# A change to a kernel

A Trainium2 kernel in raw Bass. Each change is traced through the code before it is run; then its result is given, and at the end why.

## The inputs

From the reference program:

~~~python
kernel_name = 'mk_adj_resnorm_d1_adj_512_245d84'
_drawn_inputs = setup_inputs
def setup_inputs(seed: int = 0):
    np.random.seed(seed)
    _w = jnp.asarray
    def _rec_inputs():
        import jax
        import jax.numpy as jnp
        _gk = jax.random.key(seed)
        x = -0.0005963 + 1.001 * jax.random.normal(jax.random.fold_in(_gk, 1), (6144, 512), jnp.float32)
        _a = jax.random.bernoulli(jax.random.fold_in(_gk, 2), 0.00130208, (6144, 6144))
        _a = jnp.logical_or(_a, jnp.swapaxes(_a, -1, -2))
        _a = jnp.logical_or(_a, jnp.eye(6144, dtype=bool))
        adj = _a.astype(jnp.int32)
        return x, adj
    x, adj = _rec_inputs()
    def _L0_gnn_setup():
        import jax, jax.numpy as jnp
        import numpy as np
        N = 6144
        IN_F = 512
        H = 8
        DH = 64
        ALPHA = 0.2
        NEG = -1000000000.0
        key = jax.random.key(seed)
        k1, k2, k3, k4, k5 = jax.random.split(key, 5)
        x = jax.random.normal(k1, (N, IN_F), dtype=jnp.float32)
        adj = jax.random.randint(k2, (N, N), 0, 2, dtype=jnp.int32)
        W = jax.random.normal(k3, (H * DH, IN_F), dtype=jnp.float32) * (2.0 / (IN_F + H * DH)) ** 0.5
        b = jnp.zeros((H * DH,), dtype=jnp.float32)
        aw = jax.random.normal(k4, (H, DH, 2), dtype=jnp.float32) * (2.0 / (DH + 2)) ** 0.5
        return {'x': x, 'adj': adj, 'W': W, 'b': b, 'aw': aw}
    _L0_gnn_all = _L0_gnn_setup()
    _L0_gnn_in = {k: v for k, v in _L0_gnn_all.items() if k in ('W', 'b', 'aw', )}
    del _L0_gnn_all
    return {
        "x": x,
        "adj": adj,
        "L0_gnn_W": _L0_gnn_in["W"],
        "L0_gnn_b": _L0_gnn_in["b"],
        "L0_gnn_aw": _L0_gnn_in["aw"],
    }
def setup_inputs(seed=0):
    import zlib
    import numpy as np
    out = dict(_drawn_inputs(seed))
    spreads = {'L0_gnn_b': (0.0, 0.1)}
    factors = {}
    for name, (base, spread) in spreads.items():
        noise = np.random.default_rng([zlib.crc32(name.encode()), seed]).standard_normal(out[name].shape)
        drawn = base * np.exp(spread * noise) if base else spread * noise
        out[name] = jnp.asarray(drawn.astype(out[name].dtype))
    for name, factor in factors.items():
        out[name] = (out[name] * factor).astype(out[name].dtype)
    return out
~~~

## The kernel

This version passes the check below. Parts that the changes do not touch are left out, as marked.

~~~python
from contextlib import ExitStack
import concourse.bass as bass
from concourse import mybir
N, F_IN, HEADS, DH = 6144, 512, 8, 64
F_OUT = HEADS * DH
P = 128
TILES = N // P
KB = F_IN // P
CHUNK = 1024
CHUNKS = N // CHUNK
CT = CHUNK // P
COL = DH + 1
PAIR = 2 * COL
PER_BANK = 512 // PAIR
BANKS = -(-CT // PER_BANK)
GROUP = 16
# ... lines 17 to 24 stand in the diff
MASKS = TILES // (HEADS - 2)
MASKS_FIRST = TILES // HEADS
# ... lines 27 to 34 stand in the diff
ALPHA, EPS = 0.2, 1e-5
WORD_SCALE = 2.0 ** 22
# ... lines 37 to 39 left out
def slot_count(i, slot, slots):
    return (i - slot) * (16 // slots) + 16
def at(tensor, *index):
    keys = tuple(bass.ds(i, 1) if not isinstance(i, slice) else i for i in index)
# ... lines 44 to 48 left out
def project_block(nc, ctx, t, keep):
    dt, ALU, ACT, AX = mybir.dt, mybir.AluOpType, mybir.ActivationFunctionType, mybir.AxisListType
    f32, f16 = dt.float32, dt.float16
    def sb(name, shape, d=f32):
        return ctx.enter_context(nc.sbuf_tensor(name, shape, d))
    def sem(name):
        return ctx.enter_context(nc.semaphore(name))
    w_t = sb("w_t", [P, KB, F_OUT])
    bias_row = sb("bias_row", [P, F_OUT])
# ... lines 58 to 69 stand in the diff
    lead = sb("lead", [P, 2, TILES * HEADS])
    g = sb("g", [P, TILES, HEADS])
    s_word = sb("s_word", [P, TILES * HEADS])
    s_rows = sb("s_rows", [P, 3, P])
    att_row = sb("att_row", [P, 2, F_OUT])
# ... lines 75 to 80 stand in the diff
    consts_set, ident_set = sem("consts_set"), sem("ident_set")
    projected, h_out, h_maxed = sem("projected"), sem("h_out"), sem("h_maxed")
# ... lines 83 to 88 stand in the diff
    h_first_out, h_stored = sem("h_first_out"), [sem(f"h_stored{k}") for k in range(2)]
    rows_turned, rows_out, rows_stored = sem("rows_turned"), sem("rows_out"), sem("rows_stored")
    y_set, hi_set, lo_set = sem("y_set"), sem("hi_set"), sem("lo_set")
    raw0_loaded = [sem(f"raw0_loaded{k}") for k in range(RAW)]
    mask0_set, step_set = sem("mask0_set"), sem("step_set")
    x_tiles = t["x_t"].rearrange("(kb k) (t j) -> t k kb j", k=P, j=P)
    adj_tiles = t["adj_t"].rearrange("(t j) i -> t j i", j=P)
# ... lines 96 to 101 stand in the diff
        @block.sync
        def _(sp):
# ... lines 104 to 108 left out
            sp.dma_start(bias_row[:, :], t["b"].broadcast_to([P, F_OUT])).then_inc(rows_loaded, 16)
            sp.dma_start(att_row[:, :, :].rearrange("p w f -> p (w f)"), t["att"].broadcast_to([P, 2 * F_OUT])).then_inc(rows_loaded, 16)
            with sp.Fori(1, TILES // XS) as n:
                for k in range(XS):
                    sp.wait_ge(projected, n * XS + (k + 1 - XS))
                    sp.dma_start(x_t[:, k, :, :], x_tiles[bass.ds(n * XS + k, 1)].rearrange("o k kb j -> (o k) kb j")
# ... lines 115 to 118 left out
            sp.dma_start(keep["s_sb"][:, 0, :], t["s_rows"].rearrange("(f t) j -> f (t j)", t=CT)[0:1, :].broadcast_to([P, CHUNK])
# ... lines 120 to 122 left out
        def _(pool):
            nc.gpsimd.memset(keep["step"][:, :], -HALF_STEP).then_inc(step_set, 1)
            nc.gpsimd.memset(ident[:, :], 0.0).then_inc(consts_set, 1)
            pool.wait_ge(consts_set, 1)
            nc.gpsimd.affine_select(out=ident[:, :], in_=ident[:, :], compare_op=ALU.not_equal, fill=1.0,
                                    base=0, pattern=[[-1, P]], channel_multiplier=1).then_inc(ident_set, 1)
            pool.wait_ge(rows_loaded, 32)
            def multiply(i, k, used):
# ... lines 131 to 146 stand in the diff
                act.dma_start(keep["raw"][:, k, :], adj_tiles[bass.ds(i, 1), :, 0:CHUNK].rearrange("o j i -> (o j) i")
                              ).then_inc(raw0_loaded[k], 16)
            def mask0_of(i):
                tile = keep["mask"][0][:, i, :]
                return tile.bitcast(dt.float8e4) if i in POOL_TILES else tile
            def make_masks(g, reload):
                for k in range(GROUP):
                    i = g * GROUP + k
                    act.wait_ge(raw0_loaded[k % RAW], slot_count(i, k % RAW, RAW))
                    nc.scalar.activation(mask0_of(i),
                                         keep["raw"][:, k % RAW, :], ACT.Sigmoid, bias=keep["step"][:, 0:1], scale=2 * HALF_STEP, saturate=False).then_inc(mask0_set, 1)
                    if reload or k + RAW < GROUP:
                        act.wait_ge(mask0_set, i + 1)
                        load_raw(i + RAW, k % RAW)
# ... lines 161 to 168 stand in the diff
            for n in range(GROUPS - 1):
                make_masks(n, True)
# ... lines 171 to 179 left out
            nc.scalar.activation(s_rows[:, :, :], ps_w[:, 0:3 * P].rearrange("p (a j) -> p a j", a=3), ACT.Copy
                                 ).then_inc(rows_out, 1)
            for half in HALVES:
                act.wait_ge(y_set, half + 1)
                nc.scalar.activation(vals[:, 0, tiles_of(half), 0:COL], h_first[:, tiles_of(half), :], ACT.Copy).then_inc(hi_set, 1)
            for k in range(2):
                act.wait_ge(h_stored[k], 16 * (TILES // STORE_T // 2))
        @block.vector
        def _(dve):
            def take(i, k, used):
                dve.wait_ge(projected, i + 1)
                if k % STORE_T == 0 and not isinstance(used, int):
# ... lines 192 to 200 stand in the diff
                nc.vector.tensor_reduce(at(score, i, slice(None)), product[:, k % 2, :, :].rearrange("p w (h d) -> p (w h) d", h=HEADS),
                                        AX.X, ALU.add).then_inc(scores_set, 1)
            dve.wait_ge(rows_loaded, 32)
            take(0, 0, 0)
            for k in range(1, 2 * STORE_T):
                take(k, k, 0)
                add_up(k - 1, k - 1)
            with dve.Fori(1, TILES // (2 * STORE_T)) as n:
                for k in range(2 * STORE_T):
                    take(n * 2 * STORE_T + k, k, n)
                    add_up(n * 2 * STORE_T + (k - 1), k - 1)
            add_up(TILES - 1, TILES - 1)
            dve.wait_ge(scores_set, TILES)
            dve.wait_ge(h_maxed, TILES)
# ... lines 215 to 220 stand in the diff
                                    u_view.rearrange("p (c t) h -> p c t h", c=CHUNKS),
                                    v_max.unsqueeze(1).unsqueeze(1).broadcast_to([P, CHUNKS, CT, HEADS]), ALU.add
                                    ).then_inc(scale_set, 1)
            nc.vector.tensor_tensor(arg[:, 1, :].rearrange("p (t h) -> p t h", h=HEADS), v_view,
                                    v_max.unsqueeze(1).broadcast_to([P, TILES, HEADS]), ALU.subtract).then_inc(args_set, 1)
            nc.vector.tensor_scalar(h_bound[:, :], all_max[:, HEADS:HEADS + 1], TINY, None, ALU.max).then_inc(scale_set, 1)
            dve.wait_ge(scale_set, 2)
            nc.vector.tensor_scalar(arg[:, 0, :], lead[:, 0, :], 0.0, None, ALU.max).then_inc(args_set, 1)
            nc.vector.reciprocal(keep["inv_bound"][:, :], h_bound[:, :]).then_inc(scale_set, 1)
            nc.vector.tensor_copy(h_first[:, :, DH], h_bound[:, 0:1].broadcast_to([P, TILES])).then_inc(bound_placed, 1)
            dve.wait_ge(scale_set, 3)
            nc.vector.tensor_scalar(h_scale[:, :], keep["inv_bound"][:, :], PART_SCALE, None, ALU.mult).then_inc(scale_set, 1)
            dve.wait_ge(exps_set, 3)
            dve.wait_ge(scale_set, 4)
            words = (s_word, keep["r_word"])
# ... lines 236 to 241 stand in the diff
                for out in (lead[:, a, :], words[a][:, :]):
                    nc.vector.tensor_scalar(out.bitcast(dt.int32), arg[:, a, :].bitcast(dt.int32), HALF, None,
                                            ALU.bitwise_and).then_inc(leads_set, 1)
            dve.wait_ge(leads_set, 4)
            for a in range(2):
                nc.vector.tensor_tensor(expo[:, a, :], arg[:, a, :], lead[:, a, :], ALU.subtract).then_inc(words_set, 1)
            dve.wait_ge(words_set, 4)
            for a in range(2):
                low = words[a][:, :].bitcast(f16).rearrange("p (n two) -> p n two", two=2)[:, :, 0]
                nc.vector.tensor_scalar(low, expo[:, a, :], LEAST_REST, None, ALU.max).then_inc(words_set, 1)
# ... lines 252 to 258 stand in the diff
                own = h_first[:, tiles_of(half), :]
                nc.vector.tensor_tensor(own, own, scaled_g[:, tiles_of(half), 0].unsqueeze(2).broadcast_to([P, TILES // 2, COL]),
                                        ALU.mult).then_inc(y_set, 1)
            for half in HALVES:
                dve.wait_ge(hi_set, half + 1)
                nc.vector.tensor_tensor(vals[:, 0, tiles_of(half), COL:PAIR], h_first[:, tiles_of(half), :],
                                        vals[:, 0, tiles_of(half), 0:COL], ALU.subtract).then_inc(lo_set, 1)
        @block.tensor
        def _(pe):
            def project(i, k, used):
                pe.wait_ge(x_loaded[k], slot_count(i, k, XS))
                if used:
                    pe.wait_ge(h_out, i - 1)
                for kb in range(KB):
                    if isinstance(i, int) and i == 0:
                        pe.wait_ge(w_loaded[kb], 16)
                    last = nc.tensor.matmul(ps_h[k % 2][:, :], x_t[:, k, kb, :], w_t[:, kb, :], start=kb == 0, stop=kb == KB - 1)
                last.then_inc(projected, 1)
            for k in range(XS):
                project(k, k, k >= 2)
# ... lines 279 to 286 stand in the diff
def attend_block(nc, ctx, t, keep):
    dt, ALU, ACT = mybir.dt, mybir.AluOpType, mybir.ActivationFunctionType
    f32, f16, bf16 = dt.float32, dt.float16, dt.bfloat16
    def sb(name, shape, d=f32):
        return ctx.enter_context(nc.sbuf_tensor(name, shape, d))
    def sem(name):
        return ctx.enter_context(nc.semaphore(name))
    mask = (keep["mask"][0], mask_bytes(sb, "odd"))
    def mask_of(odd, k):
        tile = mask[odd][:, k, :]
        return tile if k in DVE_TILES else tile.bitcast(dt.float8e4)
    raw, step, r_word, neg_r_word = keep["raw"], keep["step"], keep["r_word"], keep["neg_r_word"]
# ... lines 299 to 306 stand in the diff
    den = sb("den", [P, CT])
    inv = sb("inv", [P, CT])
    res = sb("res", [P, CT, F_OUT])
    moments = sb("moments", [P, CT, 6])
    spread = sb("spread", [P, CT, 2])
    std = sb("std", [P, CT])
    rstd = sb("rstd", [P, CT])
    shift = sb("shift", [P, CT])
    eps = sb("eps", [P, 1])
    s_ps = [ctx.enter_context(nc.psum_tensor(f"s_ps{k}", [P, CHUNK], f32)) for k in range(2)]
    acc = [ctx.enter_context(nc.psum_tensor(f"acc{k}", [P, 512], f32)) for k in range(BANKS)]
    def halves(k):
        return (word[:, k, :].bitcast(bf16).rearrange("p (n two) -> p n two", two=2)[:, :, 1],
                word[:, k, :].bitcast(f16).rearrange("p (n two) -> p n two", two=2)[:, :, 0])
    tiles_done = sem("tiles_done")
    banks_done = sem("banks_done")
    dve_words = sem("dve_words")
# ... lines 324 to 329 stand in the diff
    raw_loaded = [sem(f"raw_loaded{k}") for k in range(RAW)]
    masks_made = sem("masks_made")
# ... lines 332 to 339 left out
    sp_waited, pool_waited = sem("sp_waited2"), sem("pool_waited")
    act_waited, dve_waited = sem("act_waited"), sem("dve_waited")
    moments_set, spreads_set = sem("moments_set"), sem("spreads_set")
# ... lines 343 to 355 stand in the diff
    frames = CHUNKS * HEADS
    POOL_NORM = 3
    def first_chunk(c):
        return isinstance(c, int) and c == 0
    def splits_next(c, h):
        return first_chunk(c) and not (isinstance(h, int) and h == HEADS - 1)
    def masks_in(c, h):
        if first_chunk(c):
# ... lines 364 to 367 left out
    def mask_tile(c, h, k):
        return h * MASKS_FIRST + k if first_chunk(c) else (h - 1) * MASKS + k
    def over_frames(engine, frame, first_head_done, chunk_done, heads_unrolled=False):
        def chunk(c, odd, first, last):
# ... lines 372 to 387 left out
    with nc.Block() as block:
        @block.sync
        def _(sp):
            def load_s(f, slot):
                sp.dma_start(s_sb[:, slot, :], s_frames[bass.ds(f, 1), :].broadcast_to([P, CHUNK])).then_inc(s_loaded[slot], 16)
            def load_values(head, slot):
                sp.dma_start(vals[:, slot, :, :], t["values"][bass.ds(head, 1)].rearrange("o p t c -> (o p) t c")
                             ).then_inc(vals_loaded, 16)
            def store_values(head, slot):
                sp.dma_start(t["values"][bass.ds(head, 1)].rearrange("o p t c -> (o p) t c"), vals[:, slot, :, :]
                             ).then_inc(vals_stored[slot], 16)
            def load_raw(c, h, k):
                j = mask_tile(c, h, k)
                sp.wait_ge(masks_made, c * TILES + j + 1)
                sp.dma_start(raw[:, k % RAW, :],
                             adj_tiles[bass.ds(j, 1), :, bass.ds((c + 1) * CHUNK, CHUNK)]
                             .rearrange("o j i -> (o j) i")).then_inc(raw_loaded[k % RAW], 16)
            def frame(c, h, f, odd, h_odd, follows, last):
                splits = splits_next(c, h)
                masks = masks_in(c, h)
                for k in range(min(masks, RAW)):
                    load_raw(c, h, k)
# ... lines 410 to 415 stand in the diff
                    if not splits:
                        sp.wait_ge(tiles_done, f * TILES + RING)
                        sp.sem_inc(sp_waited, 1)
                        if first_chunk(c):
                            for k in range(2):
                                sp.wait_ge(vals_stored[k], 16 * HEADS // 2)
                        sp.wait_ge(vals_loaded, (f + 1) * 16)
                        load_values(0 if isinstance(h, int) and h == HEADS - 1 else h + 1, 1 - h_odd)
                if splits:
# ... lines 425 to 434 stand in the diff
                else:
                    for k in range(RAW, masks):
                        load_raw(c, h, k)
            def store(c):
                sp.wait_ge(normed, (c + 1) * (CT - POOL_NORM))
                sp.sem_inc(sp_waited, 1)
                sp.wait_ge(pool_normed, (c + 1) * POOL_NORM)
                sp.dma_start(out_chunks[bass.ds(c, 1)].rearrange("o i t f -> (o i) t f"), res[:, :, :]).then_inc(stored, 16)
            def first_head_done(c, follows):
                if follows:
                    store(c - 1)
                    sp.wait_ge(stored, c * 16)
                sp.dma_start(res[:, :, :], x_chunks[bass.ds(c, 1)].rearrange("o i t f -> (o i) t f")).then_inc(res_loaded, 16)
            sp.sem_inc(s_loaded[0], 16)
            sp.sem_inc(vals_loaded, 16)
# ... lines 450 to 453 left out
        def _(act):
            act.sem_inc(s_placed, 1)
            act.sem_inc(masks_made, RAW)
            act.sem_inc(sums_out, BANKS)
            def place(f, slot):
                act.wait_ge(s_loaded[slot], slot_count(f, slot, 2))
                nc.scalar.activation(s_ps[slot][:, :], s_sb[:, slot, :], ACT.Copy).then_inc(s_placed, 1)
            def make_mask(c, h, odd, k):
                j = mask_tile(c, h, k)
                act.wait_ge(raw_loaded[k % RAW], slot_count(c * TILES + j, k % RAW, RAW))
                act.sem_inc(act_waited, 1)
                nc.scalar.activation(mask_of(1 - odd, j), raw[:, k % RAW, :], ACT.Sigmoid,
                                     bias=step[:, 0:1], scale=2 * HALF_STEP, saturate=False).then_inc(masks_made, 1)
            def unmasked(f, h, h_odd, a):
                k = POOL_TILES[a]
                out = word[:, k % RING, :]
                at_r = bass.ds(h * TILES + k, 1)
                act.wait_ge(tiles_done, f * TILES + (k + 1))
# ... lines 472 to 477 stand in the diff
                    if b < BANKS - 1:
                        act.wait_ge(banks_done, f * (BANKS - 1) + (b + 1))
                    else:
                        act.wait_ge(tiles_done, (f + 1) * TILES + RING)
                    n = min(PER_BANK, CT - b * PER_BANK)
                    nc.scalar.activation(sums[:, b * PER_BANK:b * PER_BANK + n, :],
                                         acc[b][:, 0:n * PAIR].rearrange("p (t c) -> p t c", t=n), ACT.Copy
                                         ).then_inc(sums_out, 1)
            def deviate(c):
                act.wait_ge(spreads_set, (c + 1) * CT)
                nc.scalar.activation(std[:, :], spread[:, :, 1], ACT.Sqrt, bias=eps[:, 0:1]).then_inc(stds_set, 1)
            def norm_out(c, tiles):
                act.wait_ge(shifts_set, c + 1)
                for k in tiles:
                    nc.scalar.activation(res[:, k, :], res[:, k, :], ACT.Identity, bias=shift[:, k:k + 1],
# ... lines 493 to 504 stand in the diff
                        if follows:
# ... lines 506 to 524 stand in the diff
                take_sums(frames - 1)
                deviate(CHUNKS - 1)
                norm_out(CHUNKS - 1, range(CT - POOL_NORM))
            act.wait_ge(eps_set, 1)
            place(0, 0)
            over_frames(act, frame, lambda c, follows: None, chunk_done, heads_unrolled=True)
# ... lines 531 to 541 stand in the diff
                nc.vector.reciprocal(inv[:, :], den[:, :]).then_inc(invs_set, 1)
            def take_moments(k):
                nc.vector.bn_stats(moments[:, k, :], res[:, k, :]).then_inc(moments_set, 1)
            def gather_moments(c, k):
                dve.wait_ge(moments_set, c * CT + (k + 1))
                dve.sem_inc(dve_waited, 1)
                nc.vector.bn_aggr(spread[:, k, :], moments[:, k, :]).then_inc(spreads_set, 1)
            def invert_std(c):
# ... lines 550 to 552 left out
                nc.vector.scalar_tensor_tensor(out=shift[:, :], in0=spread[:, :, 0], scalar=-1.0, in1=rstd[:, :],
                                               op0=ALU.mult, op1=ALU.mult).then_inc(shifts_set, 1)
            def frame(c, h, f, odd, h_odd, follows, last):
                first_head = isinstance(h, int) and h == 0
                norm = first_head and follows
                if first_head:
                    dve.wait_ge(masks_made, c * TILES + RAW)
# ... lines 560 to 566 stand in the diff
                        dve.wait_ge(heads_added, f + 1)
                    if norm and 0 <= k - MOMENTS_AT < CT:
# ... lines 569 to 575 stand in the diff
                dve.wait_ge(heads_added, frames + 1)
                for k in range(CT):
# ... lines 578 to 580 left out
                gather_moments(CHUNKS - 1, CT - 1)
                invert_std(CHUNKS - 1)
            over_frames(dve, frame, lambda c, follows: None, chunk_done)
# ... lines 584 to 596 stand in the diff
                tile = word[:, k % RING, :]
# ... lines 598 to 607 stand in the diff
                q = p // 2
# ... lines 609 to 615 stand in the diff
                nc.gpsimd.tensor_tensor(num, sums[:, :, 0:COL], sums[:, :, COL:PAIR], ALU.add).then_inc(summed, 1)
                pool.wait_ge(summed, f + 1)
                pool.sem_inc(pool_waited, 1)
                nc.gpsimd.tensor_scalar(den[:, :], num[:, :, DH], TINY, keep["inv_bound"][:, 0:1], ALU.max, ALU.mult
                                        ).then_inc(dens_set, 1)
            def add_head(f, c, h):
                pool.wait_ge(invs_set, f + 1)
                nc.gpsimd.tensor_tensor(head_out, head_out, inv[:, :].unsqueeze(2).broadcast_to([P, CT, DH]), ALU.mult
                                        ).then_inc(heads_out, 1)
                pool.wait_ge(heads_out, f + 2)
                pool.wait_ge(res_loaded, c * 16 + 16)
                cols = res[:, :, bass.ds(h * DH, DH)]
                nc.gpsimd.tensor_tensor(cols, cols, head_out, ALU.add).then_inc(heads_added, 1)
            def norm_out(c, tiles):
                pool.wait_ge(shifts_set, c + 1)
                pool.sem_inc(pool_waited, 1)
                for k in tiles:
                    nc.gpsimd.tensor_scalar(res[:, k, :], res[:, k, :], rstd[:, k:k + 1], shift[:, k:k + 1],
                                            ALU.mult, ALU.add).then_inc(pool_normed, 1)
            def frame(c, h, f, odd, h_odd, follows, last):
                first_head = isinstance(h, int) and h == 0
                norm = first_head and follows
                splits = splits_next(c, h)
                if first_head:
# ... lines 640 to 656 stand in the diff
                add_parts(frames - 1)
                add_head(frames - 1, CHUNKS - 1, HEADS - 1)
                norm_out(CHUNKS - 1, range(CT - POOL_NORM, CT))
            over_frames(pool, frame, lambda c, follows: None, chunk_done)
        @block.tensor
        def _(pe):
            pe.sem_inc(tiles_done, RING)
# ... lines 664 to 670 stand in the diff
            def multiply(h_odd, g, k, b):
                first = isinstance(g, int) and g == 0 and k == 0
                hi, lo = halves(k)
                v = at(vals, h_odd, g * SPAN + k, slice(None))
                for i in range(b * PER_BANK, min((b + 1) * PER_BANK, CT)):
                    place = i % PER_BANK
                    out = acc[b][:, place * PAIR:(place + 1) * PAIR]
# ... lines 678 to 681 left out
            def by_tile(f, h_odd, g, ks):
                for k in ks:
                    wait_word(f, g, k)
                    for b in range(BANKS):
                        last = multiply(h_odd, g, k, b)
                    last.then_inc(tiles_done, 1)
            def by_bank(f, h_odd, g, ks):
                for b in range(BANKS):
                    if g == 0:
                        pe.wait_ge(sums_out, f * BANKS + (b + 1))
                    for k in ks:
                        if b == 0:
                            wait_word(f, g, k)
                        last = multiply(h_odd, g, k, b)
                        if b == BANKS - 1:
                            last.then_inc(tiles_done, 1)
                    if g == SPANS - 1 and b < BANKS - 1:
                        last.then_inc(banks_done, 1)
            with pe.Fori(0, frames) as f:
                h_odd = f & 1
                pe.wait_ge(vals_loaded, (f + 1) * 16)
                by_bank(f, h_odd, 0, range(EDGE))
                by_tile(f, h_odd, 0, range(EDGE, SPAN))
                with pe.Fori(1, SPANS - 1) as g:
                    by_tile(f, h_odd, g, range(SPAN))
                by_tile(f, h_odd, SPANS - 1, range(SPAN - EDGE))
                by_bank(f, h_odd, SPANS - 1, range(SPAN - EDGE, SPAN))
def build(nc, t):
# ... lines 710 to 716 stand in the diff
        keep = {
            "mask": (mask_bytes(sb, "even"),),
            "raw": sb("raw", [P, RAW, CHUNK], dt.int32),
            "step": sb("step", [P, 1], dt.float32),
            "r_word": sb("r_word", [P, HEADS * TILES], dt.float32),
            "neg_r_word": sb("neg_r_word", [P, HEADS * TILES], dt.float32),
# ... lines 723 to 728 stand in the diff
        with ExitStack() as first:
            project_block(nc, first, t, keep)
        with ExitStack() as second:
            attend_block(nc, second, t, keep)
def kernel(x, adj, L0_gnn_W, L0_gnn_b, L0_gnn_aw):
# ... lines 734 to 737 left out
    att = np.ascontiguousarray(aw.transpose(2, 0, 1)).reshape(1, 2 * F_OUT)
# ... lines 739 to 741 left out
    t = {n: nc.dram_tensor(f"{n}_dram", a.shape, mybir.dt.from_np(a.dtype), kind="ExternalInput").ap()
# ... lines 743 to 747 left out
~~~

## The check

Each version is built for the chip and then run in the instruction-level simulator with its race detector on. The run must end, and the outputs must be finite and agree with the reference within bounds. A version can fail by a data race, a semaphore race, a deadlock, NaN or inf, wrong values, a read of memory that it has not written, or a refusal by the build. The simulator fills memory that was never written with NaN and refuses most reads of bytes that still belong to an earlier tile.

## Change 1, to the kernel above

~~~diff
--- before.py
+++ after.py
@@ -17,8 +17,10 @@
 GROUPS = TILES // GROUP
 SPAN = 12
 SPANS = TILES // SPAN
-POOL_TILES = (2, 6, 10, 14, 17, 23, 26, 29, 35, 38, 41, 47)
-DVE_TILES = tuple(k for k in range(TILES) if k not in POOL_TILES)
+POOL_TILES = (2, 6, 10, 14, 18, 22, 26, 30, 34, 38, 43, 46)
+SWING = 40
+SWING_AFTER = 9
+DVE_TILES = tuple(k for k in range(TILES) if k != SWING and k not in POOL_TILES)
 POOL_FRAME, DVE_FRAME = len(POOL_TILES), len(DVE_TILES)
 RING = 12
 EDGE = 3
@@ -27,8 +29,9 @@
 PIECE = 6
 PIECES = TILES // PIECE
 LEADS_FROM = 4
+MASKS_FROM = 2
 INVERT_AT = 16
-MOMENTS_AT = 26
+MOMENTS_AT = 21
 STORE_T = 4
 HALF_STEP = 100.0
 RAW = 2
@@ -58,12 +61,14 @@
     ident = sb("ident", [P, P])
     XS = 4
     x_t = sb("x_t", [P, XS, KB, P])
-    h = sb("h", [P, 2 * STORE_T, F_OUT])
+    h = sb("h", [P, 2, HEADS, STORE_T, DH])
     h_first = sb("h_first", [P, TILES, COL])
     score = sb("score", [P, TILES, 2 * HEADS])
     h_max = sb("h_max", [P, TILES])
     part_max = sb("part_max", [P, HEADS + 1])
     all_max = sb("all_max", [P, HEADS + 1])
+    top = sb("top", [HEADS + 1, 1])
+    den_vals = sb("den_vals", [P, HEADS, TILES])
     h_scale = sb("h_scale", [P, 1])
     arg = sb("arg", [P, 2, TILES * HEADS])
     expo = sb("expo", [P, 2, TILES * HEADS])
@@ -75,6 +80,7 @@
     product = sb("product", [P, 2, 2, F_OUT])
     h_bound, scaled_g, vals = keep["h_bound"], keep["scaled_g"], keep["vals"]
     ps_h = [ctx.enter_context(nc.psum_tensor(f"ps_h{k}", [P, F_OUT], f32)) for k in range(2)]
+    ps_r = [ctx.enter_context(nc.psum_tensor(f"ps_r{k}", [P, 512], f32)) for k in range(2)]
     ps_w = ctx.enter_context(nc.psum_tensor("ps_w", [P, 512], f32))
     w_loaded = [sem(f"w_loaded{kb}") for kb in range(KB)]
     rows_loaded, x_loaded = sem("rows_loaded"), [sem(f"x_loaded{k}") for k in range(XS)]
@@ -83,6 +89,8 @@
     products_set, scores_set = sem("products_set"), sem("scores_set")
     s0_loaded = sem("s0_loaded")
     maxed, reduced, scale_set = sem("maxed"), sem("reduced"), sem("scale_set")
+    parts_turned, tops_set, tops_spread = sem("parts_turned"), sem("tops_set"), sem("tops_spread")
+    den_vals_set, den_leads_set, den_rests_set = sem("den_vals_set"), sem("den_leads_set"), sem("den_rests_set")
     args_set, exps_set, words_set = sem("args_set"), sem("exps_set"), sem("words_set")
     sp_waited = sem("sp_waited")
     leads_set, g_set, bound_placed = sem("leads_set"), sem("g_set"), sem("bound_placed")
@@ -96,6 +104,8 @@
     u_view = score[:, :, 0:HEADS]
     v_view = score[:, :, HEADS:2 * HEADS]
     HALVES = range(2)
+    def h_of(k):
+        return h[:, k // STORE_T, :, k % STORE_T, :]
     def tiles_of(half):
         return slice(half * TILES // 2, (half + 1) * TILES // 2)
     with nc.Block() as block:
@@ -131,16 +141,14 @@
                 pool.wait_ge(h_out, i + 1)
                 if used:
                     pool.wait_ge(scores_set, i - 1)
-                nc.gpsimd.tensor_tensor(product[:, k % 2, :, :], h[:, k, :].unsqueeze(1).broadcast_to([P, 2, F_OUT]),
-                                        att_row[:, :, :], ALU.mult).then_inc(products_set, 1)
+                nc.gpsimd.tensor_tensor(product[:, k % 2, :, :].rearrange("p w (h d) -> p w h d", h=HEADS),
+                                        h_of(k).unsqueeze(1).broadcast_to([P, 2, HEADS, DH]),
+                                        att_row[:, :, :].rearrange("p w (h d) -> p w h d", h=HEADS), ALU.mult).then_inc(products_set, 1)
             for k in range(2 * STORE_T):
                 multiply(k, k, k >= 2)
             with pool.Fori(1, TILES // (2 * STORE_T)) as n:
                 for k in range(2 * STORE_T):
                     multiply(n * 2 * STORE_T + k, k, True)
-            pool.wait_ge(maxed, 2)
-            nc.gpsimd.partition_all_reduce(all_max[:, :], part_max[:, :], P, bass.bass_isa.ReduceOp.max
-                                           ).then_inc(reduced, 1)
         @block.scalar
         def _(act):
             def load_raw(i, k):
@@ -161,8 +169,8 @@
                     if k % STORE_T == STORE_T - 1:
                         m = k // STORE_T
                         act.wait_ge(h_out, i + 1)
-                        act.dma_start(t["h"][:, bass.ds(g * (GROUP // STORE_T) + m, 1)].rearrange("p o t f -> p (o t) f"),
-                                      h[:, m % 2 * STORE_T:(m % 2 + 1) * STORE_T, :]).then_inc(h_stored[m % 2], 16)
+                        act.dma_start(t["h"][:, :, i + 1 - STORE_T:i + 1, :].rearrange("h p t d -> p h (t d)"),
+                                      h[:, m % 2, :, :, :].rearrange("p h t d -> p h (t d)")).then_inc(h_stored[m % 2], 16)
             act.wait_ge(step_set, 1)
             for k in range(RAW):
                 load_raw(k, k)
@@ -192,9 +200,10 @@
                     dve.wait_ge(h_stored[k // STORE_T], used * 16)
                 nc.vector.tensor_tensor(at(h_first, i, slice(0, DH)), ps_h[k % 2][:, 0:DH], bias_row[:, 0:DH], ALU.add
                                         ).then_inc(h_first_out, 1)
-                nc.vector.tensor_tensor(h[:, k, :], ps_h[k % 2][:, :], bias_row[:, :], ALU.add).then_inc(h_out, 1)
+                nc.vector.tensor_tensor(h_of(k), ps_h[k % 2][:, :].rearrange("p (h d) -> p h d", h=HEADS),
+                                        bias_row[:, :].rearrange("p (h d) -> p h d", h=HEADS), ALU.add).then_inc(h_out, 1)
                 dve.wait_ge(h_out, i + 1)
-                nc.vector.tensor_reduce(h_max[:, bass.ds(i, 1)], h[:, k, :], AX.X, ALU.max,
+                nc.vector.tensor_reduce(h_max[:, bass.ds(i, 1)], h_of(k), AX.XY, ALU.max,
                                         apply_absolute_value=True).then_inc(h_maxed, 1)
             def add_up(i, k):
                 dve.wait_ge(products_set, i + 1)
@@ -215,6 +224,10 @@
             nc.vector.tensor_reduce(part_max[:, 0:HEADS], v_view.rearrange("p t h -> p h t"), AX.X, ALU.max
                                     ).then_inc(maxed, 1)
             nc.vector.tensor_reduce(part_max[:, HEADS:HEADS + 1], h_max[:, :], AX.X, ALU.max).then_inc(maxed, 1)
+            dve.wait_ge(parts_turned, 1)
+            nc.vector.tensor_reduce(top[:, :], ps_r[0][0:HEADS + 1, 0:P], AX.X, ALU.max).then_inc(tops_set, 1)
+            dve.wait_ge(tops_spread, 1)
+            nc.vector.tensor_copy(all_max[:, :], ps_r[1][:, 0:HEADS + 1]).then_inc(reduced, 1)
             dve.wait_ge(reduced, 1)
             v_max = all_max[:, 0:HEADS]
             nc.vector.tensor_tensor(lead[:, 0, :].rearrange("p (c h t) -> p c t h", c=CHUNKS, h=HEADS),
@@ -236,6 +249,11 @@
             for a in range(2):
                 nc.vector.tensor_scalar(arg[:, a, :], expo[:, a, :], WORD_SCALE, None, ALU.mult).then_inc(words_set, 1)
             nc.vector.tensor_scalar(scaled_g[:, :, :], g[:, :, :], h_scale[:, 0:1], None, ALU.mult).then_inc(g_set, 1)
+            dve.wait_ge(g_set, 1)
+            nc.vector.tensor_scalar(den_vals[:, :, :], scaled_g[:, :, :].rearrange("p t h -> p h t"), h_bound[:, 0:1], None, ALU.mult
+                                    ).then_inc(den_vals_set, 1)
+            dve.wait_ge(den_vals_set, 1)
+            nc.vector.tensor_copy(keep["dens"][:, :, :, 0], den_vals[:, :, :]).then_inc(den_leads_set, 1)
             dve.wait_ge(words_set, 2)
             HALF = -65536
             for a in range(2):
@@ -252,7 +270,9 @@
             dve.wait_ge(words_set, 6)
             nc.vector.tensor_scalar(keep["neg_r_word"][:, :], keep["r_word"][:, :], -1.0, None, ALU.mult
                                     ).then_inc(words_set, 1)
-            dve.wait_ge(g_set, 1)
+            dve.wait_ge(den_leads_set, 1)
+            nc.vector.tensor_tensor(keep["dens"][:, :, :, 1], den_vals[:, :, :], keep["dens"][:, :, :, 0], ALU.subtract
+                                    ).then_inc(den_rests_set, 1)
             dve.wait_ge(bound_placed, 1)
             dve.wait_ge(h_first_out, TILES)
             for half in HALVES:
@@ -279,8 +299,13 @@
             with pe.Fori(1, TILES // XS) as n:
                 for k in range(XS):
                     project(n * XS + k, k, True)
+            pe.wait_ge(ident_set, 1)
+            pe.wait_ge(maxed, 2)
+            nc.tensor.transpose(ps_r[0][0:HEADS + 1, 0:P], part_max[:, :], ident[:, :]).then_inc(parts_turned, 1)
+            pe.wait_ge(tops_set, 1)
+            nc.tensor.transpose(ps_r[1][:, 0:HEADS + 1], top[:, 0:1].broadcast_to([HEADS + 1, P]), ident[0:HEADS + 1, 0:HEADS + 1]
+                                ).then_inc(tops_spread, 1)
             pe.wait_ge(words_set, 6)
-            pe.wait_ge(ident_set, 1)
             for a in range(3):
                 last = nc.tensor.transpose(ps_w[:, a * P:(a + 1) * P], s_word[:, a * P:(a + 1) * P], ident[:, :])
             last.then_inc(rows_turned, 1)
@@ -299,8 +324,8 @@
     s_sb = keep["s_sb"]
     word = sb("word", [P, RING, CHUNK])
     vals = keep["vals"]
-    h_piece = sb("h_piece", [P, 2, 2 * PIECE, COL])
-    y = sb("y_piece", [P, 2, PIECE, COL])
+    h_piece = sb("h_piece", [P, 2, 2 * PIECE, DH])
+    y = sb("y_piece", [P, 2, PIECE, DH])
     sums = sb("sums", [P, CT, PAIR])
     num = sums[:, :, 0:COL]
     head_out = sums[:, :, 0:DH]
@@ -324,6 +349,9 @@
     excess_set = sem("excess_set")
     maxed = sem("maxed")
     pool_words = sem("pool_words")
+    swing_excess = sem("swing_excess")
+    swing_maxed = sem("swing_maxed")
+    swing_words = sem("swing_words")
     s_loaded = [sem(f"s_loaded{k}") for k in range(2)]
     s_placed = sem("s_placed")
     vals_loaded = sem("vals_loaded")
@@ -343,13 +371,12 @@
     stds_set, rstds_set, shifts_set = sem("stds_set"), sem("rstds_set"), sem("shifts_set")
     normed, pool_normed = sem("normed"), sem("pool_normed")
     pieces_loaded = [sem(f"pieces_loaded{k}") for k in range(2)]
-    bound_set = sem("bound_set")
+    dens_placed = sem("dens_placed")
     pieces_scaled = sem("pieces_scaled")
     leads_split, rests_split = sem("leads_split"), sem("rests_split")
     vals_stored = [sem(f"vals_stored{k}") for k in range(2)]
     stored = sem("stored")
     adj_tiles = t["adj_t"].rearrange("(t j) i -> t j i", j=P)
-    pieces = t["h"].rearrange("p m t f -> p (m t) f")
     s_frames = t["s_rows"].rearrange("(f t) j -> f (t j)", t=CT)
     x_chunks = t["x"].rearrange("(c t i) f -> c i t f", t=CT, i=P)
     out_chunks = t["out"].rearrange("(c t i) f -> c i t f", t=CT, i=P)
@@ -410,6 +437,8 @@
                 if not last:
                     sp.wait_ge(pool_words, f * POOL_FRAME + 1)
                     sp.sem_inc(sp_waited, 1)
+                    sp.wait_ge(swing_words, f + 1)
+                    sp.sem_inc(sp_waited, 1)
                     sp.wait_ge(s_placed, f + 1)
                     sp.sem_inc(sp_waited, 1)
                     load_s(f + 1, 1 - h_odd)
@@ -425,10 +454,13 @@
                     for q in range(PIECES // 2):
                         if q or not (isinstance(f, int) and f == 0):
                             sp.wait_ge(pieces_scaled, f * PIECES + 2 * q)
-                        sp.dma_start(h_piece[:, q % 2, :, 0:DH], pieces[:, q * 2 * PIECE:(q + 1) * 2 * PIECE, bass.ds((h + 1) * DH, DH)]
+                        sp.dma_start(h_piece[:, q % 2, :, :].rearrange("p t d -> p (t d)"),
+                                     t["h"][bass.ds(h + 1, 1), :, q * 2 * PIECE:(q + 1) * 2 * PIECE, :].rearrange("o p t d -> p (o t d)")
                                      ).then_inc(pieces_loaded[q % 2], 16)
-                    for k in range(RAW, masks):
-                        load_raw(c, h, k)
+                        for k in range(2 * q, 2 * q + 2) if q else ():
+                            load_raw(c, h, k)
+                    sp.wait_ge(dens_placed, f + 1)
+                    sp.sem_inc(sp_waited, 1)
                     sp.wait_ge(rests_split, (f + 1) * PIECES + 2)
                     sp.sem_inc(vals_loaded, 16)
                     store_values(h + 1, 1 - h_odd)
@@ -472,6 +504,13 @@
                 nc.scalar.activation(out, s_sb[:, h_odd, :], ACT.Relu, bias=neg_r_word[:, at_r]).then_inc(excess_set, 1)
                 act.wait_ge(excess_set, f * POOL_FRAME + (a + 1))
                 nc.scalar.activation(out, out, ACT.Identity, bias=r_word[:, at_r]).then_inc(maxed, 1)
+            def unmasked_swing(f, h, h_odd):
+                out = word[:, SWING % RING, :]
+                at_r = bass.ds(h * TILES + SWING, 1)
+                act.wait_ge(tiles_done, f * TILES + (SWING + 1))
+                nc.scalar.activation(out, s_sb[:, h_odd, :], ACT.Relu, bias=neg_r_word[:, at_r]).then_inc(swing_excess, 1)
+                act.wait_ge(swing_excess, f - (HEADS - 1))
+                nc.scalar.activation(out, out, ACT.Identity, bias=r_word[:, at_r]).then_inc(swing_maxed, 1)
             def take_sums(f):
                 act.wait_ge(heads_added, f + 1)
                 for b in range(BANKS):
@@ -493,12 +532,14 @@
                                          scale=rstd[:, k:k + 1]).then_inc(normed, 1)
             def lead_piece(f, slot, p):
                 act.wait_ge(pieces_scaled, f * PIECES + (p + 3))
-                nc.scalar.activation(vals[:, slot, p * PIECE:(p + 1) * PIECE, 0:COL], y[:, p % 2, :, :], ACT.Copy).then_inc(leads_split, 1)
+                nc.scalar.activation(vals[:, slot, p * PIECE:(p + 1) * PIECE, 0:DH], y[:, p % 2, :, :], ACT.Copy).then_inc(leads_split, 1)
+            def place_dens(head, slot):
+                both = vals[:, slot, :, :].rearrange("p t (two c) -> p t two c", two=2)[:, :, :, DH]
+                nc.scalar.activation(both, keep["dens"][:, head, :, :], ACT.Copy).then_inc(dens_placed, 1)
             def frame(c, h, f, odd, h_odd, follows, last):
                 norm = isinstance(h, int) and h == 0 and follows
                 splits = splits_next(c, h)
                 masks = masks_in(c, h)
-                masks_from = POOL_FRAME - masks
                 for a in range(POOL_FRAME):
                     unmasked(f, h, h_odd, a)
                     if a == 1:
@@ -506,19 +547,24 @@
                             take_sums(f - 1)
                         if masks:
                             act.wait_ge(pool_words, f * POOL_FRAME + 1)
-                        if splits and (h_odd or follows):
-                            act.wait_ge(vals_stored[1 - h_odd], (f + h_odd) * (16 // 2))
+                            act.wait_ge(swing_words, f + 1)
+                        if splits:
+                            if h_odd or follows:
+                                act.wait_ge(vals_stored[1 - h_odd], (f + h_odd) * (16 // 2))
+                            place_dens(h + 1, 1 - h_odd)
                     if a == 5 and not last:
                         act.wait_ge(dve_words, f * DVE_FRAME + 1)
                         place(f + 1, 1 - h_odd)
                     if splits and 0 <= a - LEADS_FROM < PIECES:
                         lead_piece(f, 1 - h_odd, a - LEADS_FROM)
-                    if a >= masks_from:
-                        make_mask(c, h, odd, a - masks_from)
-                    if norm and a == 8:
+                    if MASKS_FROM <= a < MASKS_FROM + masks:
+                        make_mask(c, h, odd, a - MASKS_FROM)
+                    if a == SWING_AFTER and not first_chunk(c):
+                        unmasked_swing(f, h, h_odd)
+                    if norm and a == SWING_AFTER:
                         deviate(c - 1)
-                    if norm and a >= POOL_FRAME - 2:
-                        norm_out(c - 1, (a - (POOL_FRAME - 2),))
+                    if norm and a == SWING_AFTER + 1:
+                        norm_out(c - 1, range(2))
                 if norm:
                     norm_out(c - 1, range(2, CT - POOL_NORM))
             def chunk_done():
@@ -531,11 +577,11 @@
         @block.vector
         def _(dve):
             dve.sem_inc(dve_words, 1)
-            def make_word(f, h, odd, h_odd, k):
+            def make_word(f, h, odd, h_odd, k, made):
                 dve.wait_ge(tiles_done, f * TILES + (k + 1))
                 nc.vector.scalar_tensor_tensor(
                     out=word[:, k % RING, :], in0=s_ps[h_odd][:, :], scalar=r_word[:, bass.ds(h * TILES + k, 1)],
-                    in1=mask[odd][:, k, :], op0=ALU.max, op1=ALU.mult).then_inc(dve_words, 1)
+                    in1=mask[odd][:, k, :], op0=ALU.max, op1=ALU.mult).then_inc(made, 1)
             def invert(f):
                 dve.wait_ge(dens_set, f + 1)
                 dve.wait_ge(heads_out, f + 1)
@@ -560,7 +606,9 @@
                 dve.wait_ge(s_placed, f + 2)
                 for k in range(TILES):
                     if k in DVE_TILES:
-                        make_word(f, h, odd, h_odd, k)
+                        make_word(f, h, odd, h_odd, k, dve_words)
+                    elif k == SWING and first_chunk(c):
+                        make_word(f, h, odd, h_odd, k, swing_words)
                     if k == INVERT_AT and follows:
                         invert(f - 1)
                     if norm and k == MOMENTS_AT:
@@ -569,7 +617,7 @@
                         take_moments(k - MOMENTS_AT)
                     if norm and 0 < k - MOMENTS_AT <= CT:
                         gather_moments(c - 1, k - MOMENTS_AT - 1)
-                    if norm and k == MOMENTS_AT + CT + 4:
+                    if norm and k == MOMENTS_AT + CT + 10:
                         invert_std(c - 1)
             def chunk_done():
                 invert(frames - 1)
@@ -584,13 +632,11 @@
         @block.gpsimd
         def _(pool):
             pool.sem_inc(pool_words, 1)
+            pool.sem_inc(swing_words, 1)
             pool.sem_inc(heads_added, 1)
             pool.sem_inc(heads_out, 1)
             pool.sem_inc(pieces_scaled, 2)
             pool.sem_inc(rests_split, 2)
-            nc.gpsimd.tensor_copy(h_piece[:, :, :, DH], keep["h_bound"][:, 0:1].unsqueeze(2).broadcast_to([P, 2, 2 * PIECE])
-                                  ).then_inc(bound_set, 1)
-            pool.wait_ge(bound_set, 1)
             nc.gpsimd.memset(eps[:, :], EPS).then_inc(eps_set, 1)
             def mask_word(f, odd, a):
                 k = POOL_TILES[a]
@@ -598,10 +644,15 @@
                 pool.wait_ge(maxed, f * POOL_FRAME + (a + 1))
                 pool.sem_inc(pool_waited, 1)
                 nc.gpsimd.tensor_tensor(tile, tile, mask_of(odd, k), ALU.mult).then_inc(pool_words, 1)
+            def mask_swing(f, odd):
+                tile = word[:, SWING % RING, :]
+                pool.wait_ge(swing_maxed, f - (HEADS - 1))
+                pool.sem_inc(pool_waited, 1)
+                nc.gpsimd.tensor_tensor(tile, tile, mask_of(odd, SWING), ALU.mult).then_inc(swing_words, 1)
             def split_rest(f, slot, p):
                 pool.wait_ge(leads_split, f * PIECES + (p + 1))
-                nc.gpsimd.tensor_tensor(vals[:, slot, p * PIECE:(p + 1) * PIECE, COL:PAIR], y[:, p % 2, :, :],
-                                        vals[:, slot, p * PIECE:(p + 1) * PIECE, 0:COL], ALU.subtract).then_inc(rests_split, 1)
+                nc.gpsimd.tensor_tensor(vals[:, slot, p * PIECE:(p + 1) * PIECE, COL:COL + DH], y[:, p % 2, :, :],
+                                        vals[:, slot, p * PIECE:(p + 1) * PIECE, 0:DH], ALU.subtract).then_inc(rests_split, 1)
             def scale_piece(f, h, p):
                 pool.wait_ge(rests_split, f * PIECES + (p + 1))
                 pool.sem_inc(pool_waited, 1)
@@ -609,7 +660,7 @@
                 pool.wait_ge(pieces_loaded[q % 2], f * 32 + (q // 2 * 16 + 16))
                 nc.gpsimd.tensor_tensor(
                     y[:, p % 2, :, :], h_piece[:, q % 2, p % 2 * PIECE:(p % 2 + 1) * PIECE, :],
-                    keep["scaled_g"][:, p * PIECE:(p + 1) * PIECE, bass.ds(h + 1, 1)].broadcast_to([P, PIECE, COL]),
+                    keep["scaled_g"][:, p * PIECE:(p + 1) * PIECE, bass.ds(h + 1, 1)].broadcast_to([P, PIECE, DH]),
                     ALU.mult).then_inc(pieces_scaled, 1)
             def add_parts(f):
                 pool.wait_ge(sums_out, (f + 2) * BANKS)
@@ -640,17 +691,18 @@
                     pool.wait_ge(masks_made, c * TILES + RAW)
                 for a in range(POOL_FRAME):
                     mask_word(f, odd, a)
+                    if a == SWING_AFTER and not first_chunk(c):
+                        mask_swing(f, odd)
                     if splits and 0 <= a - LEADS_FROM < PIECES:
                         split_rest(f, 1 - h_odd, a - LEADS_FROM)
                     if splits and 0 <= a - (LEADS_FROM - 2) < PIECES:
                         scale_piece(f, h, a - (LEADS_FROM - 2))
                     if a == 1 and follows:
                         add_parts(f - 1)
-                    if a == 3 and follows:
-                        if norm:
-                            add_head(f - 1, c - 1, HEADS - 1)
-                        else:
-                            add_head(f - 1, c, h - 1)
+                    if a == 2 and norm:
+                        add_head(f - 1, c - 1, HEADS - 1)
+                    if a == 8 and follows and not norm:
+                        add_head(f - 1, c, h - 1)
                 if norm:
                     norm_out(c - 1, range(CT - POOL_NORM, CT))
             def chunk_done():
@@ -664,7 +716,7 @@
             def wait_word(f, g, k):
                 tile = SPAN + k if not isinstance(g, int) else g * SPAN + k
                 past = 0 if isinstance(g, int) else g - 1
-                for tiles, made in ((DVE_TILES, dve_words), (POOL_TILES, pool_words)):
+                for tiles, made in ((DVE_TILES, dve_words), (POOL_TILES, pool_words), ((SWING,), swing_words)):
                     if tile in tiles:
                         each = sum(tile // SPAN == 1 for tile in tiles)
                         pe.wait_ge(made, f * len(tiles) + past * each + (tiles.index(tile) + 2))
@@ -710,7 +762,7 @@
     dt = mybir.dt
     t["s_rows"] = nc.dram_tensor("s_rows_dram", (CHUNKS * HEADS * CT, P), dt.float32, kind="Internal").ap()
     t["values"] = nc.dram_tensor("values_dram", (HEADS, P, TILES, PAIR), dt.float16, kind="Internal").ap()
-    t["h"] = nc.dram_tensor("h_dram", (P, TILES // STORE_T, STORE_T, F_OUT), dt.float32, kind="Internal").ap()
+    t["h"] = nc.dram_tensor("h_dram", (HEADS, P, TILES, DH), dt.float32, kind="Internal").ap()
     with ExitStack() as ctx:
         def sb(name, shape, d):
             return ctx.enter_context(nc.sbuf_tensor(name, shape, d))
@@ -723,6 +775,7 @@
             "s_sb": sb("s_sb", [P, 2, CHUNK], dt.float32),
             "vals": sb("vals", [P, 2, TILES, PAIR], dt.float16),
             "scaled_g": sb("scaled_g", [P, TILES, HEADS], dt.float32),
+            "dens": sb("dens", [P, HEADS, TILES, 2], dt.float16),
             "h_bound": sb("h_bound", [P, 1], dt.float32),
             "inv_bound": sb("inv_bound", [P, 1], dt.float32),
         }
~~~

### Trace

1. Hunks in order.
- Constants: new `POOL_TILES`, `SWING = 40` taken out of `DVE_TILES`, `MASKS_FROM = 2`, `MOMENTS_AT = 21`.
- Project block: `h` becomes `[P, 2, HEADS, STORE_T, DH]`; new `top`, `den_vals`, `ps_r`; five readers or writers of `h` go through `h_of`; the store to `t["h"]` is head-major.
- The max over partitions moves from Pool to two PE transposes and two DVE ops (`parts_turned`, `tops_set`, `tops_spread`).
- `dens` is made by DVE (`den_vals_set`, `den_leads_set`, `den_rests_set`).
- Attend block: `h_piece` and `y` shrink to DH; `swing_excess`, `swing_maxed`, `swing_words`, `dens_placed` are new; `bound_set` goes.
- SP: a wait on `swing_words`; flat piece loads; the `load_raw` calls move inside the `q` loop.
- ACT: `unmasked_swing`, `place_dens`, masks from a=2, norm moved. DVE: `make_word(..., made)`. Pool: `mask_swing`, DH-wide splits, `add_head` moved. PE: `wait_word` knows SWING.

2. Tile tables. Spans 0, 1 and 2 hold Pool tiles at offsets 2, 6, 10 (2/6/10, 14/18/22, 26/30/34), so the dynamic spans 1 and 2 share one pattern. Span 3 has 38, 43, 46 and SWING 40, with `g` an int there. The frame is 35 + 12 + 1 = 48. For tile 40, `each` is 0 and the wait is `swing_words >= f + 2`. One initial increment plus one per frame gives f + 2 after frame f. This matches.

3. Can the `swing_words` increments mix? Pool's initial one precedes its first `mask_word`. DVE's first (f=0, k=40) waits `tiles_done >= 41`, so PE has finished 29 tiles, which needed `pool_words >= 2`. The initial increment is therefore ordered first. At f=8 Pool's swing follows `swing_maxed >= 1`, whose ACT op waits `tiles_done >= 8*48 + 41`, past PE's wait for frame 7's swing. Ordered.

4. Mask type of tile 40. `mask0_of` leaves it in the base type, and DVE reads `mask[odd][:, k, :]` plainly in chunk 0. Later `mask_of` bitcasts it to fp8 for both ACT's write and Pool's read. The two uses agree.

5. Are `s_sb` and `s_ps` protected from the swing reader? SP waits `swing_words >= f+1` before `load_s(f + 1, 1 - h_odd)`, covering frame f-1's Relu. ACT waits the same at a=1, before `place` at a=5, covering DVE's chunk-0 read. Both are closed.

6. Max over partitions. `part_max` [128, 9] transposes to `ps_r[0][0:9, 0:128]`, is reduced to `top` [9, 1], broadcast to [9, 128] and transposed by the 9x9 identity into [128, 9]. Each consumer waits on its producer: `maxed` 2, `parts_turned`, `tops_set`, `tops_spread`, `reduced`. Five PSUM banks are in use. The operand places are legal: PE reads SBUF, DVE reads PSUM.

7. `dens` lead and rest: `den_vals` waits `g_set`; the fp16 copy waits `den_vals_set`; the subtraction waits `den_leads_set`. `place_dens` writes columns 64 and 129 of `vals`, while the lead covers 0:64 and the rest 65:129. All 130 columns are written, and SP waits `dens_placed >= f+1` before the store.

8. The head-major `h`. DVE writes `h_of(k)` as [P, 8, 64]; slots 0 to 3 form `h[:, 0]`. The store puts tiles i-3 to i of all heads, with contiguous (t d), into `h_dram[h, p, t, d]`. The piece load takes head h+1, 12 tiles, in the same order. Consistent.

9. The moved raw loads. Old lines: `for k in range(RAW, masks): load_raw(c, h, k)`. New lines, inside `for q in range(PIECES // 2)`: `for k in range(2 * q, 2 * q + 2) if q else (): load_raw(c, h, k)`. PIECES = 48 // 6 = 8, so q runs 0 to 3: q=1 gives 2, 3; q=2 gives 4, 5; q=3 gives 6, 7. Does chunk 0 use eight masks per frame? `MASKS_FIRST = TILES // HEADS` = 6, and `mask_tile` is `h * MASKS_FIRST + k`, so eight heads of six cover 48. The body of `masks_in` is left out, but a stride of 6 and `masks_made` counted by tile fit only six. So k = 6 and 7 are extra.

10. Run it. Frame 0: tiles 0 to 5 load as expected. At q=3, `load_raw(0, 0, 6)` has j=6 and waits `masks_made >= 7`, that is 2 + 5 masks, which is met once mask 4 is done. It starts a DMA of tile 6 into `raw[:, 0, :]`. k=7 waits for 8, met after mask 5, and starts tile 7 into `raw[:, 1, :]`. No hang here.

11. Frame 1 (h=1): `for k in range(min(masks, RAW))` calls `load_raw(0, 1, 0)`, with j = 1*6 + 0 = 6 again. Its wait `masks_made >= 7` is already satisfied, so tile 6 is sent into `raw[:, 0, :]` a second time. Has SP learned in between that the first DMA landed? Its waits are on `dens_placed`, `rests_split`, and for the frame `pool_words`, `swing_words`, `s_placed`; none includes `raw_loaded`. ACT's first wait for tile 6 comes only in frame 1. The Trainium skill's DMA page says two DMAs on one queue are not ordered and only the completion semaphore orders them. The two writes are unordered.

12. The reader as well: ACT's `make_mask` for j=6 waits `raw_loaded[0] >= slot_count(6, 0, 2)` = 6*8 + 16 = 64. Tiles 0, 2, 4 and the first copy of 6 already give 64, so the activation may read `raw[:, 0, :]` while the second copy writes. Both copies also increment one semaphore in flight, so 64 can be met by a mixture of them, which the same skill page warns of. The count then stays 16 ahead on each slot, growing with each head, so later waits no longer cover their own load; wrong masks could follow.

13. Remaining places. `add_head` at a=2 when normalising waits `invs_set`, from DVE at k=16, needing PE past tile 4 only; Pool tile 10 is already done, so no cycle. Masks from a=2 write the other parity, whose last DVE reader is two frames back in chunks 1 on. `MOMENTS_AT = 21` still waits `heads_added`. These hold.

14. Weighing. Steps 11 and 12 are met in the second frame on every schedule: double loads of `raw` with no order between them or against ACT's read. The shared `raw_loaded` count is a semaphore fault from the same cause, and wrong masks would come later. The forecast is a data race on `raw`, with the semaphore race as the nearest alternative.

Verdict before the run: it fails with a data race (chance of passing: 6 in 100).

### Result

The version failed with a data race.

~~~text
RaceCondition: Single-core race (core 0)
WRITE(raw) without proper synchronization with prior op WRITE(raw) that updates raw_loaded0 to 64, but this WRITE only waited on raw_loaded0 >= 48. Both are SDMA packets (numbered per (queue, engine) ring, over the whole run, in the order their producers registered them): prior is packets on HWDGE queue of SP (qSPDynamicHW) engines 0,1,2,3,4,5,6,7,8,9,10,11,12,13,14,15 (#68 on engine 0); current is packets on HWDGE queue of SP (qSPDynamicHW) engines 0,1,2,3,4,5,6,7,8,9,10,11,12,13,14,15 (#72 on engine 0): same ring (engine 0), but no packet from #68 up to (not including) #72 carries DMB or WB, [cut]
Prior Instruction I-880 :  SP DMACopy wait:S[masks_made]>=7 out=[dt.int32@raw_set:[[2048, 128], [1, 1024]]] in=[dt.int32@adj_t_dram_set+4719616:[[6144, 128], [1, 1024]]] queue=qSPDynamicHW mode=Copy oob_is_err=True cce_op=AluOpType.bypass single_packet=False ant_dge_precooked=True  update:S[raw_loaded0]+=16
Current Instruction I-909 :  SP DMACopy out=[dt.int32@raw_set:[[2048, 128], [1, 1024]], R64[SP_bcreg0_lo:SP_bcreg0_hi]] in=[dt.int32@adj_t_dram_set:R[SP_tmp_907][[6144, 128], [1, 1024]], R64[SP_bcreg0_lo:SP_bcreg0_hi]] queue=qSPDynamicHW mode=Copy oob_is_err=True cce_op=AluOpType.bypass single_packet=False ant_dge_precooked=True  update:S[raw_loaded0]+=16
~~~

## Trying a fix

Steps 9 and 11 found it: I-880 is the extra `load_raw(0, 0, 6)`, taking `raw_loaded0` to 64; I-909 is head 1's load of tile 6, ordered only after 48. The message's tail is cut. The range must stop at `masks`, as the old loop did.

~~~diff
--- before.py
+++ after.py
@@ -458,5 +458,5 @@
                                      t["h"][bass.ds(h + 1, 1), :, q * 2 * PIECE:(q + 1) * 2 * PIECE, :].rearrange("o p t d -> p (o t d)")
                                      ).then_inc(pieces_loaded[q % 2], 16)
-                        for k in range(2 * q, 2 * q + 2) if q else ():
+                        for k in range(2 * q, min(2 * q + 2, masks)) if q else ():
                             load_raw(c, h, k)
                     sp.wait_ge(dens_placed, f + 1)
~~~

With six masks the ranges are 2 and 3, then 4 and 5, then empty, so each tile is loaded once and `raw_loaded` counts 16 per tile again. Each load waits for the mask that last read its slot. The interleaving makes no cycle: load 5 waits for mask 3, made at a=5, before the last piece load is needed at a=8. The risk is a hidden fault in the swing tile, the transposes or the moved normalisation. Chance of passing: 84 in 100.

The patched version passed the check.

The run confirms the bound: the race on `raw` is gone and no second fault shows; the patched version was not run on a chip. The patch cures the fault and gives up nothing of the change; no other printed loop has this slip. The tries' "With six masks" and "head 1's load" rest on the left-out body of `masks_in` and a register source, so both are likely, not shown. The swing tile, transposes and moved normalisation passed only together.

## Why change 1 failed

The rule that decides stands in the message and in the Trainium skill's DMA page: a shared ring alone orders no two writes, and the ordering a kernel author has is the completion semaphore. Before the change, `range(RAW, masks)` protected these lines, since it took its end from `masks`.

A chip could be harmed too, by the code's arithmetic. The two writes carry the same bytes, but five increments on slot 0 give 80, which is `slot_count(8, 0, 2)`, so ACT may mask tile 8 from stale data (not run).

The trace in hindsight. The forecast was right, by the real cause: steps 9 to 11 decided it. Step 1 is false where it says "five readers or writers of `h` go through `h_of`"; the diff shows three (Pool's multiply, DVE's add, DVE's reduce), while the store indexes `h` directly. Step 9 inferred six masks because the body of `masks_in` is left out; the passing run with `min(2 * q + 2, masks)` fits it. Step 11's list of waits in between is wrong: those on `pool_words`, `swing_words` and `s_placed` stand before the `q` loop in frame 0 and after the first loads in frame 1, and tile 7's wait on `masks_made` >= 8 is missing; that wait does not show that the extra load of tile 6 landed either. Step 5 is too broad where it says that ACT "waits the same at a=1": that wait on `swing_words` stands under `if masks:`, so a frame without masks skips it. There `place` is still covered, since it waits `s_loaded`, whose load SP issues only after its own wait on `swing_words`. Step 12's semaphore fault has the same root, and the patched version does not have it, since each tile is then loaded once. The passing run also met no fault in the new max, `dens`, swing tile and head-major store.

To carry over. When a loop over loads is split into fixed-size pieces inside another loop, multiply out the last piece and compare it with the old bound, since one extra load rewrites a slot and shifts its completion count.
